# A change to a kernel

A Trainium2 kernel in raw Bass. Each change is traced through the code before it is run; then its result is given, and at the end why.

## The inputs

From the reference program:

~~~python
kernel_name = 'mk_dlrm_tower_d1_rec_r8_2623c5'
~~~

The reference program's inputs, by name, type and shape:

~~~text
dense_ctx: float32 [512, 16]
ids: int32 [512, 40]
tbl_0: float32 [125000, 64]
tbl_1: float32 [12500, 64]
tbl_2: float32 [1000, 64]
tbl_3: float32 [1000, 64]
tbl_4: float32 [1000, 64]
tbl_5: float32 [125000, 64]
tbl_6: float32 [1250, 64]
tbl_7: float32 [12500, 64]
tbl_8: float32 [1250, 64]
tbl_9: float32 [12500, 64]
tbl_10: float32 [12500, 64]
tbl_11: float32 [125000, 64]
tbl_12: float32 [1000, 64]
tbl_13: float32 [12500, 64]
tbl_14: float32 [1250, 64]
tbl_15: float32 [12500, 64]
tbl_16: float32 [1250, 64]
tbl_17: float32 [1000, 64]
tbl_18: float32 [1250, 64]
tbl_19: float32 [1250, 64]
tbl_20: float32 [1250, 64]
tbl_21: float32 [1250, 64]
tbl_22: float32 [1250, 64]
tbl_23: float32 [1250, 64]
tbl_24: float32 [1000, 64]
tbl_25: float32 [1250, 64]
tbl_26: float32 [12500, 64]
tbl_27: float32 [1000, 64]
tbl_28: float32 [1000, 64]
tbl_29: float32 [1000, 64]
tbl_30: float32 [1250, 64]
tbl_31: float32 [1250, 64]
tbl_32: float32 [1000, 64]
tbl_33: float32 [1000, 64]
tbl_34: float32 [1000, 64]
tbl_35: float32 [1000, 64]
tbl_36: float32 [1000, 64]
tbl_37: float32 [1000, 64]
tbl_38: float32 [1250, 64]
tbl_39: float32 [1250, 64]
W_top1: float32 [796, 512]
b_top1: float32 [512]
W_top2: float32 [512, 256]
b_top2: float32 [256]
W_top3: float32 [256, 1]
L0_rec_W: float32 [780, 64, 64]
~~~

## The kernel

This version passes the check below.

~~~python
from contextlib import ExitStack
import concourse.bass as bass
from concourse import mybir
F32 = mybir.dt.float32
I32 = mybir.dt.int32
I16 = mybir.dt.int16
BF16 = mybir.dt.bfloat16
ALU = mybir.AluOpType
ACT = mybir.ActivationFunctionType
ROWS = 128
BANK = 512
FIELDS = 40
DIM = 64
BATCH = 512
DENSE = 16
CHUNKS = BATCH // ROWS
UNITS = FIELDS // 2
QUAD = 32
ROUND = 4
DUO_SLOTS = 3
PROD_ROUNDS = 4
PROD_SLOTS = PROD_ROUNDS * ROUND
LAG = 2
GATHER_SLOTS = 6
W_SLOTS = 8
PAIRED = 14
QUADS = (UNITS - PAIRED) // 2
BLOCK_ROUNDS = QUAD // 4
GATHER_LEAD = 8
GATHERED_FIRST = 3
def pair_index(i, j):
    return i * FIELDS - i * (i + 1) // 2 + (j - i - 1)
HOT_FIELDS = [2, 3, 4, 12, 17, 24, 27, 28]
HOT_UNITS = len(HOT_FIELDS) // 2
LANES = 128
PARTS = 3
FIELD_ORDER = HOT_FIELDS + [f for f in range(FIELDS) if f not in HOT_FIELDS]
def fields_of(u):
    return FIELD_ORDER[2 * u], FIELD_ORDER[2 * u + 1]
class Plan:
    def __init__(self):
        pairs = []
        for u in range(PAIRED):
            pairs += [("pair", k, u) for k in range(u)]
            if u % 4 == 3:
                pairs.append(("four", u - 3, u))
        full = len(pairs) // ROUND
        self.rounds = [pairs[i * ROUND:(i + 1) * ROUND] for i in range(full)]
        self.quad_start = []
        inside = pairs[full * ROUND:]
        for c in range(QUADS):
            u = PAIRED + 2 * c
            self.quad_start.append(len(self.rounds))
            inside.append(("pair", u, u + 1))
            if c == QUADS - 1:
                inside += [("own", u - 2, u - 1), ("own", u, u + 1)]
            elif u % 4 == 2 and u + 2 < UNITS:
                inside.append(("four", u - 2, u + 1))
            if len(inside) == ROUND:
                self.rounds.append(inside)
                inside = []
            for k in range(0, u, 2):
                self.rounds.append([("low", k, c), ("low", k + 1, c), ("high", k, c), ("high", k + 1, c)])
        assert not inside
        self.duos = [d for r in self.rounds for d in r]
        self.blocks = -(-len(self.rounds) // BLOCK_ROUNDS)
        assert len(self.rounds) == BLOCK_ROUNDS * (self.blocks - 1) + 1 and ROUND * 4 + DENSE == QUAD
        self.gather_after = self.gather_times()
        self.added = []
        for r in range(self.quad_start[0] + 2, len(self.rounds)):
            gathers = any(after >= ROUND * r for after in self.gather_after)
            if self.is_quad(r) and (not gathers or r % 2):
                self.added.append(r)
    def gather_times(self):
        parts = 2 * CHUNKS
        after = [0] * parts * GATHERED_FIRST
        first = HOT_UNITS + GATHERED_FIRST
        due = [max(0, self.transposed_at(u) - GATHER_LEAD) for u in range(first, UNITS)]
        at, u = 0, first
        while u < UNITS:
            pace = [(due[v - first] - at) / (v + 1 - u) for v in range(u, UNITS)]
            step = min(pace)
            end = u + pace.index(step)
            for n in range(parts * (end + 1 - u)):
                after.append(1 + int(at + step * n / parts))
            at, u = due[end - first], end + 1
        return after
    def is_quad(self, r):
        return self.rounds[r][0][0] == "low"
    def first_round(self, u):
        if u >= PAIRED:
            return self.quad_start[(u - PAIRED) // 2]
        return next(d for d, duo in enumerate(self.duos) if u in duo[1:]) // ROUND
    def transposed_at(self, u):
        if u < HOT_UNITS:
            return 0
        if u >= PAIRED:
            return ROUND * (self.first_round(u) - 2 + u % 2)
        return next(d for d, duo in enumerate(self.duos) if u in duo[1:])
    def tile_pairs(self, d, half):
        kind, k, c = self.duos[d]
        if kind == "own":
            a, b = fields_of(c if half else k)
            return ((b, a, slice(0, DIM)), None) if half else (None, (a, b, slice(0, DIM)))
        if kind == "four":
            upper, lower = fields_of(k + 2 * half), fields_of(k + 2 * half + 1)
            return (lower[1], lower[0], slice(0, DIM)), (upper[0], upper[1], slice(0, DIM))
        i = fields_of(k)[half]
        if kind == "pair":
            return tuple((i, j, slice(0, DIM)) for j in fields_of(c))
        part = slice(0, DIM // 2) if kind == "low" else slice(DIM // 2, DIM)
        u = PAIRED + 2 * c
        return tuple((i, j, part) for j in fields_of(u) + fields_of(u + 1))
    def place(self, d, half):
        r, n = divmod(d, ROUND)
        row = 4 * (r % BLOCK_ROUNDS)
        if not self.is_quad(r):
            row += 2 * (n // 2)
        return r // BLOCK_ROUNDS, 2 * (n % 2) + half, row
def dlrm_tower(nc, ids, hot_ids, lane_rows, tables, w1_in, w2_in, head_in, dense_in, w_in, identity, selector, out):
    plan = Plan()
    NBLK = plan.blocks
    H1 = w1_in.shape[2]
    H2 = w2_in.shape[2]
    M1, M2 = H1 // ROWS, H2 // ROWS
    with ExitStack() as ctx:
        def sb(name, shape, dt=F32):
            return ctx.enter_context(nc.sbuf_tensor(name, shape, dt))
        def psum(name, shape):
            return ctx.enter_context(nc.psum_tensor(name, shape, F32))
        def sem(name):
            return ctx.enter_context(nc.semaphore(name))
        ids_sb = sb("ids_sb", [ROWS, CHUNKS, FIELDS], I32)
        ident = sb("ident", [ROWS, ROWS])
        select = sb("select", [ROWS, 2, 2 * QUAD])
        per_lane = lane_rows.shape[1]
        lane_rows_sb = sb("lane_rows_sb", [LANES, per_lane])
        gathered = sb("gathered", [ROWS, GATHER_SLOTS, CHUNKS, 2 * DIM])
        x = sb("x", [ROWS, UNITS, BATCH])
        x_quad = sb("x_quad", [ROWS, 2 * QUADS, BATCH])
        w = sb("w", [ROWS, W_SLOTS, ROUND, ROWS])
        prod = sb("prod", [ROWS, PROD_SLOTS, 2, BATCH])
        zT = sb("zT", [ROWS, NBLK, BATCH])
        last_z = sb("last_z", [ROWS, BATCH])
        w1 = sb("w1", [ROWS, NBLK, H1])
        w2 = sb("w2", [ROWS, M1, H2])
        head = sb("head", [ROWS, M1 + 2 * M2])
        y_row = sb("y_row", [1, BATCH])
        hot = [prod[:, n // 2, n % 2, :].bitcast(BF16) for n in range(PROD_SLOTS)]
        hot += [x[:, u, :].bitcast(BF16) for u in range(HOT_UNITS, UNITS)]
        hot_tables = [prod[:, PROD_SLOTS - 1 - u, :, :] for u in range(HOT_UNITS)]
        hot_ids_sb = [prod[:, PROD_SLOTS - 1 - HOT_UNITS - u // 2, u % 2, :].bitcast(I16) for u in range(HOT_UNITS)]
        hot_rest = [x_quad[:, 2 * u:2 * u + 2, :] for u in range(QUADS)] + [zT[:, 0:2, :]]
        hot_last = [zT[:, 2 + u, :].bitcast(BF16) for u in range(HOT_UNITS)]
        assert HOT_UNITS * per_lane <= len(hot) and HOT_UNITS <= len(hot_rest) and 2 + HOT_UNITS < NBLK
        h1 = [prod[:, m // 2, m % 2, :] for m in range(M1)]
        h2 = [prod[:, M1 // 2 + m // 2, m % 2, :] for m in range(M2)]
        b1, b2, w3 = head[:, 0:M1], head[:, M1:M1 + M2], head[:, M1 + M2:M1 + 2 * M2]
        y_ps = psum("y_ps", [ROWS, DUO_SLOTS, 2, BANK])
        z_ps = psum("z_ps", [ROWS, BANK])
        t_ps = psum("t_ps", [ROWS, BANK])
        hot_ps = [y_ps[:, 2, 0, :], y_ps[:, 2, 1, :], y_ps[:, 1, 0, :], t_ps[:, :]][4 - HOT_UNITS:]
        h1_ps = [t_ps[:, :], y_ps[:, 0, 0, :], y_ps[:, 0, 1, :], y_ps[:, 1, 0, :]]
        h2_ps = [y_ps[:, 1, 1, :], y_ps[:, 2, 0, :]]
        out_ps = y_ps[0:1, 2, 1, :]
        assert M1 == len(h1_ps) and M2 == len(h2_ps)
        ids_loaded = sem("ids_loaded")
        ident_loaded = sem("ident_loaded")
        select_loaded = sem("select_loaded")
        head_loaded = sem("head_loaded")
        w1_loaded = sem("w1_loaded")
        dense_loaded = sem("dense_loaded")
        first_half_loaded = sem("first_half_loaded")
        lane_rows_loaded = sem("lane_rows_loaded")
        hot_ids_loaded = [sem(f"hot_ids_loaded{u}") for u in range(HOT_UNITS)]
        hot_tables_loaded = [sem(f"hot_tables_loaded{u}") for u in range(HOT_UNITS)]
        hot_ready = sem("hot_ready")
        rest_ready = sem("rest_ready")
        last_ready = sem("last_ready")
        hot_picked = sem("hot_picked")
        w_loaded = [sem(f"w_loaded{s}") for s in range(W_SLOTS)]
        unit_gathered = [sem(f"unit_gathered{s}") for s in range(GATHER_SLOTS)]
        unit_transposed = sem("unit_transposed")
        x_ready = sem("x_ready")
        quad_ready = sem("quad_ready")
        y_ready = sem("y_ready")
        prod_ready = sem("prod_ready")
        added = sem("added")
        summed = sem("summed")
        z_saved = sem("z_saved")
        last_copied = sem("last_copied")
        h1_summed = sem("h1_summed")
        h1_ready = sem("h1_ready")
        h2_summed = sem("h2_summed")
        h2_ready = sem("h2_ready")
        out_summed = sem("out_summed")
        out_ready = sem("out_ready")
        out_stored = sem("out_stored")
        block = ctx.enter_context(nc.Block())
        def upper(numbers):
            return numbers.bitcast(BF16)[:, :, 1::2]
        def copy_last(engine, m):
            for q in range(4):
                at = m * QUAD + ROUND * q
                engine.dma_start(zT[at:at + ROUND, NBLK - 1, :],
                                 last_z[q * QUAD:q * QUAD + ROUND, :]).then_inc(last_copied, 16)
        @block.sync
        def _(sp):
            for u in range(HOT_UNITS):
                sp.dma_start(hot_ids_sb[u],
                             hot_ids[u:u + 1, :].broadcast_to([LANES, 2 * BATCH])).then_inc(hot_ids_loaded[u], 16)
                if u == 0:
                    sp.wait_ge(hot_ids_loaded[0], 16)
            sp.dma_start(ident[:, :], identity).then_inc(ident_loaded, 16)
            for r in range(len(plan.rounds)):
                slot = r % W_SLOTS
                if r == 2:
                    sp.wait_ge(x_ready, 1)
                if r >= W_SLOTS:
                    sp.wait_ge(y_ready, ROUND * (r - W_SLOTS + 1))
                sp.dma_start(w[:, slot, :, :], w_in[:, ROUND * r:ROUND * (r + 1), :]).then_inc(w_loaded[slot], 16)
            sp.wait_ge(z_saved, NBLK)
            for m in range(M1 // 2):
                copy_last(sp, m)
            sp.wait_ge(out_ready, 1)
            sp.dma_start(out.rearrange("b o -> o b"), y_row[:, :]).then_inc(out_stored, 16)
            sp.wait_ge(out_stored, 16)
        @block.gpsimd
        def _(pool):
            pool.wait_ge(ids_loaded, 16)
            def gather(g):
                u, part = divmod(g, 2 * CHUNKS)
                s, c = divmod(part, CHUNKS)
                f = fields_of(u)[s]
                slot = u % GATHER_SLOTS
                if plan.gather_after[g - first]:
                    pool.wait_ge(prod_ready, plan.gather_after[g - first])
                if part == 0 and u >= HOT_UNITS + GATHER_SLOTS:
                    pool.wait_ge(unit_transposed, u - HOT_UNITS - GATHER_SLOTS + 1)
                nc.gpsimd.indirect_dma_start(
                    gathered[:, slot, c, s * DIM:(s + 1) * DIM], None, tables[f][:, :],
                    bass.IndirectOffsetOnAxis(ap=ids_sb[:, c, f:f + 1], axis=0),
                ).then_inc(unit_gathered[slot], 16)
            first = 2 * CHUNKS * HOT_UNITS
            g = first
            for r in range(len(plan.rounds)):
                while g - first < len(plan.gather_after) and plan.gather_after[g - first] < ROUND * (r + 1):
                    gather(g)
                    g += 1
                if r in plan.added:
                    for n in range(2):
                        low = (ROUND * r + n) % PROD_SLOTS
                        high = low + 2
                        pool.wait_ge(prod_ready, ROUND * r + n + 3)
                        nc.gpsimd.tensor_tensor(prod[:, low, :, :], prod[:, low, :, :], prod[:, high, :, :],
                                                ALU.add).then_inc(added, 1)
        @block.scalar
        def _(act):
            act.dma_start(ids_sb[:, :, :], ids).then_inc(ids_loaded, 16)
            act.dma_start(lane_rows_sb[:, :], lane_rows).then_inc(lane_rows_loaded, 16)
            half = per_lane // 2 * DIM
            for s, f in enumerate(fields_of(0)):
                act.dma_start(hot_tables[0][:, s, :half], tables[f][:, :half]).then_inc(first_half_loaded, 16)
            for s, f in enumerate(fields_of(0)):
                act.dma_start(hot_tables[0][:, s, half:], tables[f][:, half:]).then_inc(hot_tables_loaded[0], 16)
            act.wait_ge(hot_ids_loaded[0], 16)
            for u in range(1, HOT_UNITS):
                for s, f in enumerate(fields_of(u)):
                    act.dma_start(hot_tables[u][:, s, :], tables[f]).then_inc(hot_tables_loaded[u], 16)
            act.dma_start(select[:, :, :], selector).then_inc(select_loaded, 16)
            act.dma_start(head[:, :], head_in).then_inc(head_loaded, 16)
            for m in range(M1):
                act.dma_start(zT[(m + 1) * QUAD - DENSE:(m + 1) * QUAD, NBLK - 1, :],
                              dense_in).then_inc(dense_loaded, 16)
            def save_x(u):
                if u < HOT_UNITS:
                    act.wait_ge(hot_picked, u + 1)
                else:
                    act.wait_ge(unit_transposed, u - HOT_UNITS + 1)
                nc.scalar.copy(x[:, u, :], hot_ps[u] if u < HOT_UNITS else t_ps[:, :]).then_inc(x_ready, 1)
                if u >= PAIRED:
                    act.wait_ge(x_ready, u + 1)
                    for s in range(2):
                        for h in range(2):
                            n = 2 * (u % 2) + s
                            last = nc.scalar.copy(x_quad[n * QUAD:(n + 1) * QUAD, u - PAIRED - u % 2 + h, :],
                                                  x[s * DIM + h * QUAD:s * DIM + (h + 1) * QUAD, u, :])
                    last.then_inc(quad_ready, 1)
            def save_z(b):
                act.wait_ge(summed, BLOCK_ROUNDS * (b + 1))
                nc.scalar.copy(zT[:, b, :], z_ps[:, :]).then_inc(z_saved, 1)
            for r in range(len(plan.rounds)):
                for d in range(ROUND * r, ROUND * (r + 1)):
                    for u in range(UNITS):
                        if plan.transposed_at(u) == d:
                            save_x(u)
                if r == 12:
                    act.dma_start(w1[:, :, :], w1_in).then_inc(w1_loaded, 16)
                    act.dma_start(w2[:, :, :], w2_in).then_inc(w1_loaded, 16)
                if (r - LAG) % BLOCK_ROUNDS == BLOCK_ROUNDS - 1 and r >= LAG:
                    save_z((r - LAG) // BLOCK_ROUNDS)
            if (len(plan.rounds) - LAG) // BLOCK_ROUNDS < NBLK - 1:
                save_z(NBLK - 2)
            act.wait_ge(summed, len(plan.rounds))
            nc.scalar.copy(last_z[:, :], z_ps[:, :]).then_inc(z_saved, 1)
            act.wait_ge(z_saved, NBLK)
            for m in range(M1 // 2, M1):
                copy_last(act, m)
            act.wait_ge(head_loaded, 16)
            for m in range(M1):
                act.wait_ge(h1_summed, m + 1)
                nc.scalar.activation(h1[m], h1_ps[m], ACT.Relu, bias=b1[:, m:m + 1]).then_inc(h1_ready, 1)
            for m in range(M2):
                act.wait_ge(h2_summed, m + 1)
                nc.scalar.activation(h2[m], h2_ps[m], ACT.Relu, bias=b2[:, m:m + 1]).then_inc(h2_ready, 1)
            act.wait_ge(out_summed, 1)
            nc.scalar.copy(y_row[:, :], out_ps).then_inc(out_ready, 1)
        @block.vector
        def _(dve):
            def one_hot(u):
                dve.wait_ge(hot_ids_loaded[u], 16)
                for q in range(per_lane):
                    nc.vector.tensor_scalar(hot[per_lane * u + q], hot_ids_sb[u], lane_rows_sb[:, q:q + 1], None,
                                            ALU.is_equal).then_inc(hot_ready, 1)
            def split_rest(u):
                dve.wait_ge(hot_tables_loaded[u], 32)
                if u == 0:
                    dve.wait_ge(first_half_loaded, 32)
                nc.vector.tensor_tensor(hot_rest[u], hot_tables[u], upper(hot_tables[u]),
                                        ALU.subtract).then_inc(rest_ready, 1)
            def split_last(u):
                dve.wait_ge(rest_ready, u + 1)
                nc.vector.tensor_tensor(hot_last[u].rearrange("p (s n) -> p s n", s=2), hot_rest[u],
                                        upper(hot_rest[u]), ALU.subtract).then_inc(last_ready, 1)
            dve.wait_ge(lane_rows_loaded, 16)
            one_hot(0)
            split_rest(0)
            split_last(0)
            for u in range(1, HOT_UNITS):
                split_rest(u)
                one_hot(u)
                split_last(u)
            have = {"x": 0, "quads": 0}
            for d, (kind, k, c) in enumerate(plan.duos):
                r = d // ROUND
                if kind in ("low", "high"):
                    if c >= have["quads"]:
                        have["quads"] = c + 1
                        dve.wait_ge(quad_ready, 2 * have["quads"])
                    n = 2 * c if kind == "low" else 2 * c + 1
                    factor = x_quad[:, n:n + 1, :].broadcast_to([ROWS, 2, BATCH])
                else:
                    if c >= have["x"]:
                        have["x"] = c + 1
                        dve.wait_ge(x_ready, have["x"])
                    if kind == "own":
                        factor = x[:, k:k + 2, :]
                    elif kind == "pair":
                        factor = x[:, c:c + 1, :].broadcast_to([ROWS, 2, BATCH])
                dve.wait_ge(y_ready, d + 1)
                if d % ROUND == 0 and r >= PROD_ROUNDS:
                    dve.wait_ge(summed, r - PROD_ROUNDS + 1)
                if kind == "four":
                    nc.vector.tensor_tensor(prod[0:DIM, d % PROD_SLOTS, :, :], y_ps[0:DIM, d % DUO_SLOTS, :, :],
                                            x[0:DIM, k + 1:k + 4:2, :], ALU.mult)
                    nc.vector.tensor_tensor(prod[DIM:ROWS, d % PROD_SLOTS, :, :], y_ps[DIM:ROWS, d % DUO_SLOTS, :, :],
                                            x[DIM:ROWS, k:k + 3:2, :], ALU.mult).then_inc(prod_ready, 1)
                    continue
                nc.vector.tensor_tensor(prod[:, d % PROD_SLOTS, :, :], y_ps[:, d % DUO_SLOTS, :, :], factor,
                                        ALU.mult).then_inc(prod_ready, 1)
        @block.tensor
        def _(pe):
            def pick_rows(u, q, part):
                for s in range(2):
                    if part == PARTS - 1:
                        at = s * per_lane * DIM + q * DIM
                        weights = hot_last[u][:, at:at + DIM]
                    else:
                        weights = upper((hot_tables[u], hot_rest[u])[part])[:, s, q * DIM:(q + 1) * DIM]
                    last = nc.tensor.matmul(hot_ps[u][s * DIM:(s + 1) * DIM, :], weights,
                                            hot[per_lane * u + q][:, s * BATCH:(s + 1) * BATCH],
                                            start=q == 0 and part == 0,
                                            stop=q == per_lane - 1 and part == PARTS - 1)
                return last
            def pick_unit(u):
                if u:
                    pe.wait_ge(hot_tables_loaded[u], 32)
                    pe.wait_ge(rest_ready, u + 1)
                for q in range(per_lane):
                    if u == 0 and q % (per_lane // 2) == 0:
                        pe.wait_ge(first_half_loaded if q == 0 else hot_tables_loaded[0], 32)
                    pe.wait_ge(hot_ready, per_lane * u + q + 1)
                    pick_rows(u, q, 0)
                    if u:
                        pick_rows(u, q, 1)
                if u == 0:
                    pe.wait_ge(rest_ready, 1)
                    for q in range(per_lane):
                        pick_rows(0, q, 1)
                pe.wait_ge(last_ready, u + 1)
                for q in range(per_lane):
                    last = pick_rows(u, q, 2)
                last.then_inc(hot_picked, 1)
            def transpose_unit(u):
                turn = (u - HOT_UNITS) // GATHER_SLOTS + 1
                if u == HOT_UNITS:
                    pe.wait_ge(ident_loaded, 16)
                pe.wait_ge(unit_gathered[u % GATHER_SLOTS], 16 * 2 * CHUNKS * turn)
                pe.wait_ge(x_ready, u)
                for c in range(CHUNKS):
                    last = nc.tensor.transpose(t_ps[:, c * ROWS:(c + 1) * ROWS],
                                               gathered[:, u % GATHER_SLOTS, c, :], ident[:, :])
                last.then_inc(unit_transposed, 1)
            have = {"x": 0}
            def interact(d):
                kind, k, c = plan.duos[d]
                r = d // ROUND
                if d % ROUND == 0:
                    pe.wait_ge(w_loaded[r % W_SLOTS], 16 * (r // W_SLOTS + 1))
                need = (c if kind in ("own", "four") else k) + 1
                if d == 1:
                    need = max(need, HOT_UNITS - 1)
                if need > have["x"]:
                    pe.wait_ge(x_ready, need)
                    have["x"] = need
                if d >= DUO_SLOTS:
                    pe.wait_ge(prod_ready, d - DUO_SLOTS + 1)
                if kind == "four":
                    for half in range(2):
                        for side in range(2):
                            rows = slice((1 - side) * DIM, (2 - side) * DIM)
                            last = nc.tensor.matmul(
                                y_ps[side * DIM:(side + 1) * DIM, d % DUO_SLOTS, half, :],
                                w[rows, r % W_SLOTS, d % ROUND, half * DIM:(half + 1) * DIM],
                                x[rows, k + 2 * half + 1 - side, :], start=True, stop=True)
                    last.then_inc(y_ready, 1)
                    return
                for half in range(2):
                    rows = slice(half * DIM, half * DIM + DIM)
                    u = k + half if kind == "own" else k
                    last = nc.tensor.matmul(y_ps[:, d % DUO_SLOTS, half, :], w[rows, r % W_SLOTS, d % ROUND, :],
                                            x[rows, u, :], start=True, stop=True)
                last.then_inc(y_ready, 1)
            def sum_round(r):
                b, _, row = plan.place(ROUND * r, 0)
                quad = plan.is_quad(r)
                if row == 0 and b:
                    pe.wait_ge(z_saved, b)
                closes = row == QUAD - 4 or r == len(plan.rounds) - 1
                if r in plan.added:
                    pe.wait_ge(added, 2 * (plan.added.index(r) + 1))
                    duos = range(ROUND * r, ROUND * r + 2)
                else:
                    pe.wait_ge(prod_ready, ROUND * (r + 1))
                    duos = range(ROUND * r, ROUND * (r + 1))
                for d in duos:
                    for half in range(2):
                        _, q, row = plan.place(d, half)
                        last = nc.tensor.matmul(z_ps[q * QUAD:(q + 1) * QUAD, :],
                                                select[:, 1 if quad else 0, QUAD - row:2 * QUAD - row],
                                                prod[:, d % PROD_SLOTS, half, :],
                                                start=(r % BLOCK_ROUNDS == 0 and d < ROUND * r + 2),
                                                stop=closes and d >= duos[-1] - 1)
                last.then_inc(summed, 1)
            def layer1(m, blocks, first=False, last=False):
                for b in blocks:
                    rows = slice(m * QUAD, (m + 1) * QUAD) if b == NBLK - 1 else slice(0, ROWS)
                    done = nc.tensor.matmul(h1_ps[m], w1[rows, b, m * ROWS:(m + 1) * ROWS], zT[rows, b, :],
                                            start=first and b == blocks[0], stop=last and b == blocks[-1])
                return done
            for r in range(len(plan.rounds)):
                for d in range(ROUND * r, ROUND * (r + 1)):
                    for u in range(UNITS):
                        if plan.transposed_at(u) == d:
                            if u < HOT_UNITS:
                                pick_unit(u)
                            else:
                                transpose_unit(u)
                    interact(d)
                if r == LAG:
                    pe.wait_ge(select_loaded, 16)
                if r >= LAG:
                    sum_round(r - LAG)
            sum_round(len(plan.rounds) - LAG)
            pe.wait_ge(w1_loaded, 32)
            full = list(range(NBLK - 1))
            layer1(0, full[:-1], first=True)
            pe.wait_ge(z_saved, NBLK - 1)
            layer1(0, full[-1:])
            for r in range(len(plan.rounds) - LAG + 1, len(plan.rounds)):
                sum_round(r)
            for m in range(1, M1 - 1):
                layer1(m, full, first=True)
            pe.wait_ge(dense_loaded, 16 * M1)
            pe.wait_ge(last_copied, 16 * 4 * M1)
            for m in range(M1 - 1):
                layer1(m, [NBLK - 1], last=True).then_inc(h1_summed, 1)
            layer1(M1 - 1, [NBLK - 1], first=True)
            layer1(M1 - 1, full, last=True).then_inc(h1_summed, 1)
            for m in range(M2):
                for k in range(M1):
                    if m == 0:
                        pe.wait_ge(h1_ready, k + 1)
                    last = nc.tensor.matmul(h2_ps[m], w2[:, k, m * ROWS:(m + 1) * ROWS], h1[k],
                                            start=(k == 0), stop=(k == M1 - 1))
                last.then_inc(h2_summed, 1)
            pe.wait_ge(head_loaded, 16)
            for k in range(M2):
                pe.wait_ge(h2_ready, k + 1)
                last = nc.tensor.matmul(out_ps, w3[:, k:k + 1], h2[k], start=(k == 0), stop=(k == M2 - 1))
            last.then_inc(out_summed, 1)
def kernel(**inputs):
    import numpy as np
    import concourse.bacc as bacc
    from concourse.bass_utils import run_bass_kernel_spmd
    plan = Plan()
    identity = np.eye(ROWS, dtype=np.float32)
    selector = np.zeros((ROWS, 2, 2 * QUAD), np.float32)
    for e in range(ROWS):
        selector[e, 0, QUAD + e // DIM] = 1.0
        selector[e, 1, QUAD + e // QUAD] = 1.0
    W = np.asarray(inputs["L0_rec_W"])
    w_rows = np.zeros((ROWS, len(plan.duos), ROWS), np.float32)
    W_top1 = np.asarray(inputs["W_top1"])
    w1_rows = np.zeros((ROWS, plan.blocks, W_top1.shape[1]), np.float32)
    parts = [(m, slice(m * ROWS, (m + 1) * ROWS)) for m in range(W_top1.shape[1] // ROWS)]
    for d in range(len(plan.duos)):
        for half in range(2):
            b, q, row = plan.place(d, half)
            for side, pair in enumerate(plan.tile_pairs(d, half)):
                if pair is None:
                    continue
                i, j, part = pair
                p = pair_index(min(i, j), max(i, j))
                n = part.stop - part.start
                rows, at = (1 - side, half) if plan.duos[d][0] == "four" else (half, side)
                w_rows[rows * DIM:(rows + 1) * DIM, d, at * n:(at + 1) * n] = (W[p] if i < j else W[p].T)[:, part]
                if b < plan.blocks - 1:
                    w1_rows[q * QUAD + row + side, b] = W_top1[p]
                else:
                    for m, columns in parts:
                        w1_rows[m * QUAD + ROUND * q + row + side, b, columns] = W_top1[p, columns]
    pairs = FIELDS * (FIELDS - 1) // 2
    for m, columns in parts:
        w1_rows[(m + 1) * QUAD - DENSE:(m + 1) * QUAD, plan.blocks - 1, columns] = W_top1[pairs:, columns]
    def by_rows(a):
        a = np.asarray(a)
        return a.reshape(-1, ROWS, a.shape[-1] if a.ndim > 1 else 1).transpose(1, 0, 2)
    w2_rows = by_rows(inputs["W_top2"])
    head = np.concatenate([by_rows(inputs[n])[:, :, 0] for n in ("b_top1", "b_top2", "W_top3")], axis=1)
    nc = bacc.Bacc("TRN2", target_bir_lowering=False, num_devices=1)
    arrays = {}
    def given(name, array):
        array = np.ascontiguousarray(array)
        arrays[name] = array
        return nc.dram_tensor(name, array.shape, mybir.dt.from_np(array.dtype), kind="ExternalInput").ap()
    hot_rows = inputs[f"tbl_{HOT_FIELDS[0]}"].shape[0]
    per_lane = -(-hot_rows // LANES)
    lane_rows = np.arange(LANES * per_lane, dtype=np.float32).reshape(LANES, -1)
    hot_ids = np.ascontiguousarray(np.asarray(inputs["ids"])[:, HOT_FIELDS].T).view(np.int16)[:, ::2]
    hot_ids = hot_ids.reshape(HOT_UNITS, 2 * BATCH)
    assert LANES * per_lane < 2 ** 15
    def table(f):
        rows = np.asarray(inputs[f"tbl_{f}"])
        if f in HOT_FIELDS:
            rows = np.concatenate([rows, np.zeros((LANES * per_lane - len(rows), DIM), np.float32)])
            rows = rows.reshape(LANES, per_lane * DIM)
        return given(f"in_tbl_{f}", rows)
    tables = [table(f) for f in range(FIELDS)]
    ids = given("ids_rows", np.asarray(inputs["ids"]).reshape(CHUNKS, ROWS, FIELDS).transpose(1, 0, 2))
    out = nc.dram_tensor("out_0", (BATCH, 1), F32, kind="ExternalOutput").ap()
    dlrm_tower(nc, ids, given("hot_ids", hot_ids), given("lane_rows", lane_rows), tables, given("w1_rows", w1_rows), given("w2_rows", w2_rows), given("head_rows", head),
               given("dense_rows", np.asarray(inputs["dense_ctx"]).T), given("w_rows", w_rows),
               given("identity", identity), given("selector", selector), out)
    r = run_bass_kernel_spmd(nc, [arrays], core_ids=[0])
    return r.results[0]["out_0"]
~~~

## The check

Each version is built for the chip and then run in the instruction-level simulator with its race detector on. The run must end, and the outputs must be finite and agree with the reference within bounds. A version can fail by a data race, a semaphore race, a deadlock, NaN or inf, wrong values, a read of memory that it has not written, or a refusal by the build. The simulator fills memory that was never written with NaN and refuses most reads of bytes that still belong to an earlier tile. The race detector takes semaphore waits and drains, with what follows from them, as order. Queue order serves between TensorE's matmuls and transposes, except in the row-tile case below; on another engine it does not order a compute instruction's write after an earlier compute instruction's read, whatever the distance. It also counts as data races, when nothing orders them, two engines on one PSUM bank and 32-partition quadrant, reads included; two matmuls from different row tiles of one tiling mode into one bank and quadrant; and two Pool instructions in which different Q7 cores both read or both write the same 16 partitions, the cores being counted from each operand's start partition. A wait on an engine's compute instruction covers its earlier compute instructions. Most reads of SBUF or PSUM bytes last written under another tensor's name are refused, padding included.

## Change 1, to the kernel above

~~~diff
--- before.py
+++ after.py
@@ -33,6 +33,7 @@
 HOT_FIELDS = [2, 3, 4, 12, 17, 24, 27, 28]
 HOT_UNITS = len(HOT_FIELDS) // 2
 LANES = 128
+WARM_UP = 10
 PARTS = 3
 FIELD_ORDER = HOT_FIELDS + [f for f in range(FIELDS) if f not in HOT_FIELDS]
 def fields_of(u):
@@ -142,6 +143,7 @@
         prod = sb("prod", [ROWS, PROD_SLOTS, 2, BATCH])
         zT = sb("zT", [ROWS, NBLK, BATCH])
         last_z = sb("last_z", [ROWS, BATCH])
+        zeros = last_z[:, :].bitcast(BF16)
         w1 = sb("w1", [ROWS, NBLK, H1])
         w2 = sb("w2", [ROWS, M1, H2])
         head = sb("head", [ROWS, M1 + 2 * M2])
@@ -155,15 +157,16 @@
         assert HOT_UNITS * per_lane <= len(hot) and HOT_UNITS <= len(hot_rest) and 2 + HOT_UNITS < NBLK
         h1 = [prod[:, m // 2, m % 2, :] for m in range(M1)]
         h2 = [prod[:, M1 // 2 + m // 2, m % 2, :] for m in range(M2)]
+        batch_halves = [slice(0, BATCH // 2), slice(BATCH // 2, BATCH)]
         b1, b2, w3 = head[:, 0:M1], head[:, M1:M1 + M2], head[:, M1 + M2:M1 + 2 * M2]
         y_ps = psum("y_ps", [ROWS, DUO_SLOTS, 2, BANK])
         z_ps = psum("z_ps", [ROWS, BANK])
         t_ps = psum("t_ps", [ROWS, BANK])
         hot_ps = [y_ps[:, 2, 0, :], y_ps[:, 2, 1, :], y_ps[:, 1, 0, :], t_ps[:, :]][4 - HOT_UNITS:]
         h1_ps = [t_ps[:, :], y_ps[:, 0, 0, :], y_ps[:, 0, 1, :], y_ps[:, 1, 0, :]]
-        h2_ps = [y_ps[:, 1, 1, :], y_ps[:, 2, 0, :]]
-        out_ps = y_ps[0:1, 2, 1, :]
-        assert M1 == len(h1_ps) and M2 == len(h2_ps)
+        h2_ps = [[y_ps[:, 1, 1, :], y_ps[:, 2, 0, :]], h1_ps[0:2]]
+        out_ps = [y_ps[0:1, 2, 1, :], z_ps[0:1, :]]
+        assert M1 == len(h1_ps) and M2 == len(h2_ps[0])
         ids_loaded = sem("ids_loaded")
         ident_loaded = sem("ident_loaded")
         select_loaded = sem("select_loaded")
@@ -174,6 +177,7 @@
         lane_rows_loaded = sem("lane_rows_loaded")
         hot_ids_loaded = [sem(f"hot_ids_loaded{u}") for u in range(HOT_UNITS)]
         hot_tables_loaded = [sem(f"hot_tables_loaded{u}") for u in range(HOT_UNITS)]
+        zeros_ready = sem("zeros_ready")
         hot_ready = sem("hot_ready")
         rest_ready = sem("rest_ready")
         last_ready = sem("last_ready")
@@ -222,7 +226,7 @@
             sp.wait_ge(z_saved, NBLK)
             for m in range(M1 // 2):
                 copy_last(sp, m)
-            sp.wait_ge(out_ready, 1)
+            sp.wait_ge(out_ready, 2)
             sp.dma_start(out.rearrange("b o -> o b"), y_row[:, :]).then_inc(out_stored, 16)
             sp.wait_ge(out_stored, 16)
         @block.gpsimd
@@ -310,16 +314,18 @@
             for m in range(M1):
                 act.wait_ge(h1_summed, m + 1)
                 nc.scalar.activation(h1[m], h1_ps[m], ACT.Relu, bias=b1[:, m:m + 1]).then_inc(h1_ready, 1)
-            for m in range(M2):
-                act.wait_ge(h2_summed, m + 1)
-                nc.scalar.activation(h2[m], h2_ps[m], ACT.Relu, bias=b2[:, m:m + 1]).then_inc(h2_ready, 1)
-            act.wait_ge(out_summed, 1)
-            nc.scalar.copy(y_row[:, :], out_ps).then_inc(out_ready, 1)
+            for n, part in enumerate(batch_halves):
+                for m in range(M2):
+                    act.wait_ge(h2_summed, M2 * n + m + 1)
+                    nc.scalar.activation(h2[m][:, part], h2_ps[n][m][:, part], ACT.Relu,
+                                         bias=b2[:, m:m + 1]).then_inc(h2_ready, 1)
+            act.wait_ge(out_summed, 2)
+            nc.scalar.copy(y_row[:, batch_halves[1]], out_ps[1][:, batch_halves[1]]).then_inc(out_ready, 1)
         @block.vector
         def _(dve):
-            def one_hot(u):
+            def one_hot(u, chunks):
                 dve.wait_ge(hot_ids_loaded[u], 16)
-                for q in range(per_lane):
+                for q in chunks:
                     nc.vector.tensor_scalar(hot[per_lane * u + q], hot_ids_sb[u], lane_rows_sb[:, q:q + 1], None,
                                             ALU.is_equal).then_inc(hot_ready, 1)
             def split_rest(u):
@@ -333,12 +339,18 @@
                 nc.vector.tensor_tensor(hot_last[u].rearrange("p (s n) -> p s n", s=2), hot_rest[u],
                                         upper(hot_rest[u]), ALU.subtract).then_inc(last_ready, 1)
             dve.wait_ge(lane_rows_loaded, 16)
-            one_hot(0)
+            every = list(range(per_lane))
+            nc.vector.memset(zeros[:, :], 0.0).then_inc(zeros_ready, 1)
+            half = per_lane // 2
+            one_hot(0, every[:half])
             split_rest(0)
+            one_hot(0, every[half:])
             split_last(0)
             for u in range(1, HOT_UNITS):
+                early = 3 if u == 1 else 0
+                one_hot(u, every[:early])
                 split_rest(u)
-                one_hot(u)
+                one_hot(u, every[early:])
                 split_last(u)
             have = {"x": 0, "quads": 0}
             for d, (kind, k, c) in enumerate(plan.duos):
@@ -368,6 +380,8 @@
                     continue
                 nc.vector.tensor_tensor(prod[:, d % PROD_SLOTS, :, :], y_ps[:, d % DUO_SLOTS, :, :], factor,
                                         ALU.mult).then_inc(prod_ready, 1)
+            dve.wait_ge(out_summed, 1)
+            nc.vector.tensor_copy(y_row[:, batch_halves[0]], out_ps[0][:, batch_halves[0]]).then_inc(out_ready, 1)
         @block.tensor
         def _(pe):
             def pick_rows(u, q, part):
@@ -382,21 +396,28 @@
                                             start=q == 0 and part == 0,
                                             stop=q == per_lane - 1 and part == PARTS - 1)
                 return last
+            def warm_up():
+                pe.wait_ge(zeros_ready, 1)
+                for _ in range(WARM_UP):
+                    nc.tensor.matmul(y_ps[:, 0, 0, :], zeros[:, 0:ROWS], zeros[:, 0:BANK], start=True, stop=True)
             def pick_unit(u):
-                if u:
-                    pe.wait_ge(hot_tables_loaded[u], 32)
-                    pe.wait_ge(rest_ready, u + 1)
+                half = per_lane // 2
                 for q in range(per_lane):
-                    if u == 0 and q % (per_lane // 2) == 0:
-                        pe.wait_ge(first_half_loaded if q == 0 else hot_tables_loaded[0], 32)
+                    if q == 0:
+                        pe.wait_ge(hot_tables_loaded[u] if u else first_half_loaded, 32)
                     pe.wait_ge(hot_ready, per_lane * u + q + 1)
+                    if u == 0 and q < half:
+                        pick_rows(0, q, 0)
+                        continue
+                    if u == 0 and q == half:
+                        pe.wait_ge(hot_tables_loaded[0], 32)
+                        pe.wait_ge(rest_ready, 1)
+                        for before in range(half):
+                            pick_rows(0, before, 1)
+                    if q == 0:
+                        pe.wait_ge(rest_ready, u + 1)
                     pick_rows(u, q, 0)
-                    if u:
-                        pick_rows(u, q, 1)
-                if u == 0:
-                    pe.wait_ge(rest_ready, 1)
-                    for q in range(per_lane):
-                        pick_rows(0, q, 1)
+                    pick_rows(u, q, 1)
                 pe.wait_ge(last_ready, u + 1)
                 for q in range(per_lane):
                     last = pick_rows(u, q, 2)
@@ -468,6 +489,7 @@
                     done = nc.tensor.matmul(h1_ps[m], w1[rows, b, m * ROWS:(m + 1) * ROWS], zT[rows, b, :],
                                             start=first and b == blocks[0], stop=last and b == blocks[-1])
                 return done
+            warm_up()
             for r in range(len(plan.rounds)):
                 for d in range(ROUND * r, ROUND * (r + 1)):
                     for u in range(UNITS):
@@ -497,18 +519,26 @@
                 layer1(m, [NBLK - 1], last=True).then_inc(h1_summed, 1)
             layer1(M1 - 1, [NBLK - 1], first=True)
             layer1(M1 - 1, full, last=True).then_inc(h1_summed, 1)
-            for m in range(M2):
+            def layer2(n, m):
                 for k in range(M1):
-                    if m == 0:
+                    if n == 0 and m == 0:
                         pe.wait_ge(h1_ready, k + 1)
-                    last = nc.tensor.matmul(h2_ps[m], w2[:, k, m * ROWS:(m + 1) * ROWS], h1[k],
-                                            start=(k == 0), stop=(k == M1 - 1))
+                    last = nc.tensor.matmul(h2_ps[n][m][:, batch_halves[n]], w2[:, k, m * ROWS:(m + 1) * ROWS],
+                                            h1[k][:, batch_halves[n]], start=(k == 0), stop=(k == M1 - 1))
                 last.then_inc(h2_summed, 1)
+            def layer3(n):
+                for k in range(M2):
+                    pe.wait_ge(h2_ready, M2 * n + k + 1)
+                    last = nc.tensor.matmul(out_ps[n][:, batch_halves[n]], w3[:, k:k + 1], h2[k][:, batch_halves[n]],
+                                            start=(k == 0), stop=(k == M2 - 1))
+                last.then_inc(out_summed, 1)
+            layer2(0, 0)
+            layer2(0, 1)
+            layer2(1, 0)
             pe.wait_ge(head_loaded, 16)
-            for k in range(M2):
-                pe.wait_ge(h2_ready, k + 1)
-                last = nc.tensor.matmul(out_ps, w3[:, k:k + 1], h2[k], start=(k == 0), stop=(k == M2 - 1))
-            last.then_inc(out_summed, 1)
+            layer3(0)
+            layer2(1, 1)
+            layer3(1)
 def kernel(**inputs):
     import numpy as np
     import concourse.bacc as bacc
~~~

### Trace

1. Hunks in order.
 - `WARM_UP = 10`: a constant.
 - `zeros = last_z[:, :].bitcast(BF16)`: a second view of `last_z`, [128, 1024] bf16.
 - `batch_halves`: columns 0:256 and 256:512.
 - `h2_ps` becomes two pairs: (y_ps[1,1], y_ps[2,0]) and (t_ps, y_ps[0,0]). `out_ps` becomes y_ps[2,1] partition 0 and z_ps partition 0.
 - `zeros_ready`: a new semaphore.
 - sync: `out_ready` wait goes from 1 to 2.
 - scalar: second-layer activations per batch half; the final copy covers only the second half, after `out_summed` 2.
 - vector: a memset; `one_hot` takes a chunk list and is interleaved with `split_rest`; a final `tensor_copy` of the first half.
 - tensor: `warm_up`, reordered `pick_unit`, `layer2`/`layer3` by half.

2. Sizes first. `hot_tables[u]` is [128, 2, 512] and receives `tables[f]` of [128, per_lane*64], so `per_lane` is 8 and `half` is 4 chunks (256 columns). PROD_SLOTS is 16. `hot` has 16 entries in prod slots 0..7 and then x units 4..19. Tables sit in slots 15..12; ids sit in slots 11 (units 0, 1) and 10 (units 2, 3). Unit 0 uses hot 0..7 (slots 0..3), unit 1 uses 8..15 (slots 4..7), unit 2 uses x[4..11], unit 3 uses x[12..19].

3. Are the zeros written before they are read, under the same name? `nc.vector.memset(zeros[:, :], 0.0).then_inc(zeros_ready, 1)` covers 1024 bf16 per partition, the whole of `last_z`. PE does `pe.wait_ge(zeros_ready, 1)` and then reads columns 0:128 and 0:512. The tensor is `last_z` in both cases. bf16 operands into a 512-column fp32 bank are legal.

4. Can ACT overwrite `last_z` while PE still reads it? The later write follows `act.wait_ge(summed, len(plan.rounds))`. That increment belongs to PE matmuls issued after the warm-up, and the Trainium skill's TensorE page says matmuls start and complete in program order. A wait on such an increment also covers the memset, through `zeros_ready`. Ordered.

5. Does the warm-up disturb bank y_ps[0,0]? It writes it ten times with `start=True, stop=True`, and nobody reads the result. `hot_ps` is y_ps[2,0], y_ps[2,1], y_ps[1,0], t_ps, so picking uses other banks. The next writer of y_ps[0,0] is `interact(0)`, again on PE with `start=True`. The warm-up matmul spans all 128 rows while `interact(0)` half 0 uses rows 0..63: a full-array matmul followed by a half tile, not two row tiles of one mode, and after all four picks. DVE reads the bank only after `y_ready` 1. Stale bits vanish under `start=True`.

6. DVE order of `hot_ready`: unit 0 chunks 0..3 give 1..4, then `split_rest(0)`, then chunks 4..7 give 5..8, then `split_last(0)`. Unit 1: chunks 0, 1, 2 give 9..11, `split_rest(1)`, chunks 3..7 give 12..16. Units 2 and 3: `every[:0]` is empty, so 17..24 and 25..32 follow their rest. The formula `per_lane * u + q + 1` still names the right chunk each time.

7. Do the earlier one-hots of unit 1 land on something live? They write prod slots 4 and 5 (hot 8, 9, 10); ids in slots 10 and 11 and tables in 12..15 are untouched. `one_hot` carries its own `hot_ids_loaded[u]` wait on each call. `rest_ready` and `last_ready` keep one increment per unit, in unit order.

8. PE, unit 0. q=0: waits `first_half_loaded` 32 and `hot_ready` 1, and picks part 0 from columns 0:64. q=3 reads columns 192:256, the end of the first half. q=4: `hot_ready` 5, `hot_tables_loaded[0]` 32, `rest_ready` 1, then part 1 for chunks 0..3, then parts 0 and 1 of chunk 4. q=7: parts 0 and 1. Then part 2 for 0..7 after `last_ready` 1. Each of the 24 (chunk, part) pairs appears once for each `s`; `start` is only at chunk 0 part 0, the first issued, and `stop` at chunk 7 part 2, the last issued.

9. PE, unit 1: q=0 waits for tables, `hot_ready` 9 and `rest_ready` 2, then parts 0 and 1. The moved waits stand before the reads of `hot_rest`. Unit 3 ends at `hot_ready` 32. Deadlock? DVE in this phase waits only on DMA loads and its own `rest_ready`; ACT and SP load waits do not depend on picking. SP's wait for `x_ready` 1 comes at r=2, after the loads needed here are issued. No cycle.

10. Tail counts. `layer2` issue order is (0,0), (0,1), (1,0), (1,1), giving `h2_summed` 1..4. ACT waits `M2 * n + m + 1` = 1, 2, 3, 4 in the same order. `layer3(0)` waits `h2_ready` 1 and 2; `layer3(1)` waits 3 and 4. ACT produces `h2_ready` 2 without needing anything after `layer3(0)`, and 4 needs `layer2(1,1)`, issued before `layer3(1)`. No cycle.

11. Bank reuse. Does `layer2(1, 0)` enter t_ps while ACT still reads h1's first sum there? `layer2(0, 0)` waits `pe.wait_ge(h1_ready, k + 1)` for k = 0..3, so all four first-layer reads of t_ps, y_ps[0,0], y_ps[0,1] and y_ps[1,0] are complete. `layer2(1, 1)` in y_ps[0,0] is covered too. While PE writes t_ps, ACT reads y_ps[1,1] and y_ps[2,0]; while PE writes y_ps[0,0], ACT reads t_ps. Distinct banks.

12. Does `layer3(1)` in z_ps meet ACT's final read of z_ps? That copy increments `z_saved` to NBLK; `copy_last` DMAs on SP and ACT wait for it; PE waits for `last_copied` 16*4*M1, all sixteen DMAs, long before. Ordered. `layer3(0)` in y_ps[2,1] follows the earlier product reads, since the last `sum_round` waits for `prod_ready` or `added`.

13. Concurrent output copies. DVE waits `out_summed` 1 and reads y_ps[2,1]; PE is then in y_ps[0,0] or z_ps, and ACT in t_ps, y_ps[0,0] or z_ps. No bank is shared. DVE writes `y_row` columns 0:256, ACT 256:512: disjoint. `out_ready` has one increment from each, and `sp.wait_ge(out_ready, 2)` needs both, so neither can stand in for the other.

14. Second-half writes into `h2` (prod slot 2, columns 256:512) against PE's `layer3(0)` reads of columns 0:256: disjoint. h1 in slots 0 and 1 is not rewritten. `w3` reads follow `head_loaded`. DVE `tensor_copy` from PSUM to fp32 SBUF is legal. Values change only by accumulation order in fp32.

15. Weighing: no fault was met. The riskiest new access is `layer3(1)` writing z_ps after ACT's save, closed by `pe.wait_ge(last_copied, 16 * 4 * M1)`; next is t_ps in `layer2(1, 0)`, closed by the `h1_ready` waits. The forecast is that the version passes.

Verdict before the run: it passes the check (chance of passing: 93 in 100).

### Result

The version passed the check. It also gave the right result on a Trainium2 chip.

## Why change 1 passed

A near version failed with a data race:

~~~text
PsumBankConflict: PSUM bank conflict (core 0): Activation READ(y_ps) and the earlier PE WRITE(y_ps) both use PSUM bank 3, partitions 0-31, and nothing orders them: the earlier instruction is PE instruction #1026 and engine Activation is only synchronized with PE instructions through #1018.
Prior Instruction I-2821 :  PE Matmult out=[dt.float32@y_ps_set+1792:[[3072, 128], [1, 256]]] in=[dt.float32@prod_set+1792:[[16384, 128], [1, 256]], dt.float32@w2_set+768:[[1024, 128], [1, 128]]] start_tensor_calc=False stop_tensor_calc=True tile_size=(128, 128) tile_position=(0, 0)  update:S[h2_summed]++1
[cut]
~~~

From that version to this one (the hunks that bear on the fault; 2 others are left out):

~~~diff
--- before.py
+++ after.py
@@ -165,7 +165,7 @@
         hot_ps = [y_ps[:, 2, 0, :], y_ps[:, 2, 1, :], y_ps[:, 1, 0, :], t_ps[:, :]][4 - HOT_UNITS:]
         h1_ps = [t_ps[:, :], y_ps[:, 0, 0, :], y_ps[:, 0, 1, :], y_ps[:, 1, 0, :]]
-        h2_ps = [y_ps[:, 1, 1, :], y_ps[:, 2, 0, :]]
-        out_ps = y_ps[0:1, 2, 1, :]
-        assert M1 == len(h1_ps) and M2 == len(h2_ps)
+        h2_ps = [[y_ps[:, 1, 1, :], y_ps[:, 2, 0, :]], h1_ps[0:2]]
+        out_ps = [y_ps[0:1, 2, 1, :], z_ps[0:1, :]]
+        assert M1 == len(h1_ps) and M2 == len(h2_ps[0])
         ids_loaded = sem("ids_loaded")
         ident_loaded = sem("ident_loaded")
@@ -318,8 +318,8 @@
                 for m in range(M2):
                     act.wait_ge(h2_summed, M2 * n + m + 1)
-                    nc.scalar.activation(h2[m][:, part], h2_ps[m][:, part], ACT.Relu,
+                    nc.scalar.activation(h2[m][:, part], h2_ps[n][m][:, part], ACT.Relu,
                                          bias=b2[:, m:m + 1]).then_inc(h2_ready, 1)
             act.wait_ge(out_summed, 2)
-            nc.scalar.copy(y_row[:, batch_halves[1]], out_ps[:, batch_halves[1]]).then_inc(out_ready, 1)
+            nc.scalar.copy(y_row[:, batch_halves[1]], out_ps[1][:, batch_halves[1]]).then_inc(out_ready, 1)
         @block.vector
         def _(dve):
@@ -524,5 +524,5 @@
                     if n == 0 and m == 0:
                         pe.wait_ge(h1_ready, k + 1)
-                    last = nc.tensor.matmul(h2_ps[m][:, batch_halves[n]], w2[:, k, m * ROWS:(m + 1) * ROWS],
+                    last = nc.tensor.matmul(h2_ps[n][m][:, batch_halves[n]], w2[:, k, m * ROWS:(m + 1) * ROWS],
                                             h1[k][:, batch_halves[n]], start=(k == 0), stop=(k == M1 - 1))
                 last.then_inc(h2_summed, 1)
~~~

The riskiest place is the second layer, where PE begins batch half 1 while ACT still evacuates half 0. `layer2(1, 0)` is issued with no wait on `h2_ready`; its only protection is its bank. With `h2_ps = [[y_ps[:, 1, 1, :], y_ps[:, 2, 0, :]], h1_ps[0:2]]` it writes `t_ps`, whose first-layer sum ACT has already read: `layer2(0, 0)` waits for `h1_ready` up to 4.

The near version used `h2_ps[m]` for both halves. Its message shows this: the PE write at `y_ps_set+1792` is bank 3 (1536) plus column 256, with weights at `w2_set+768` (k = 3, m = 0), so it is the last matmul of `layer2(1, 0)`. ACT was synchronized only through #1018. With four matmuls per call, that fits the end of `layer2(0, 0)`, and #1026 the end of `layer2(1, 0)`. The reader is likely the half-0, m = 0 activation; its operand is cut from the message. Disjoint columns do not help.

The rule, in the message and in the Trainium skill's PSUM page, is that two engines must be ordered per bank and 32-partition quadrant, whatever the columns.

`out_ps` is split likewise, so `layer3(1)` writes `z_ps` while DVE may read `y_ps[2,1]`.

The trace in hindsight. Step 11 decided it: it names `t_ps` and `y_ps[0,0]` for half 1, closes their earlier reads by the four `h1_ready` waits, and notes ACT's half-0 reads lie in other banks. Step 13 does the same for the two output banks. Step 15 ranked `z_ps` above `t_ps`; the near run shows a bank conflict at the second-layer accumulators. The pass settles the warm-up's use of bank `y_ps[0,0]` and the reordered picks for the checker; the chip run gave the right result.

To carry over. When a layer is split into column halves so that PE starts one half while another engine reads the other, check that the halves use different PSUM banks or that a wait orders them; disjoint columns of one bank and quadrant still collide.
